# A change to a kernel

A Trainium2 kernel in raw Bass. Each change is traced through the code before it is run; then its result is given, and at the end why.

## The inputs

From the reference program:

~~~python
kernel_name = 'mk_seq_preln_d2_jaxref_r8_4417a1'
~~~

The reference program's inputs, by name, type and shape:

~~~text
L0_attn_x: float32 [2, 1024, 128]
L0_attn_ln1_g: float32 [2, 128]
L0_attn_ln1_b: float32 [2, 128]
L0_attn_ln2_g: float32 [2, 128]
L0_attn_ln2_b: float32 [2, 128]
L0_attn_wq: float32 [2, 128, 128]
L0_attn_bq: float32 [2, 128]
L0_attn_wk: float32 [2, 128, 128]
L0_attn_bk: float32 [2, 128]
L0_attn_wv: float32 [2, 128, 128]
L0_attn_bv: float32 [2, 128]
L0_attn_wo: float32 [2, 128, 128]
L0_attn_w1: float32 [2, 128, 512]
L0_attn_b1: float32 [2, 512]
L0_attn_w2: float32 [2, 512, 128]
L0_ffn_wqkv: float32 [2, 128, 1536]
L0_ffn_q_scale: float32 [2, 64]
L0_ffn_k_scale: float32 [2, 64]
L0_ffn_wo: float32 [2, 512, 128]
L0_ffn_ln_g: float32 [2, 128]
L0_ffn_ln_b: float32 [2, 128]
L0_ffn_w1: float32 [2, 128, 682]
L0_ffn_b1: float32 [2, 682]
L0_ffn_w2: float32 [2, 341, 128]
L0_ffn_b2: float32 [2, 128]
L1_attn_qkv_w: float32 [128, 384]
L1_attn_qkv_b: float32 [384]
L1_attn_rq_w: float32 [128, 32]
L1_attn_rq_b: float32 [32]
L1_attn_rkv_w: float32 [128, 64]
L1_attn_rkv_b: float32 [64]
L1_attn_rout_w: float32 [32, 128]
L1_attn_rout_b: float32 [128]
L1_attn_out_w: float32 [128, 128]
L1_attn_out_b: float32 [128]
L1_attn_gl_w: float32 [8, 1]
L1_attn_gr_w: float32 [8, 1]
L1_ffn_Wr: float32 [128, 64]
L1_ffn_br: float32 [64]
L1_ffn_Wup: float32 [64, 128, 32]
L1_ffn_bup: float32 [64, 32]
L1_ffn_Wgate: float32 [64, 128, 32]
L1_ffn_bgate: float32 [64, 32]
L1_ffn_Wdown: float32 [64, 32, 128]
L1_ffn_bdown: float32 [64, 128]
~~~

## The kernel

This version passes the check below. Parts that the changes do not touch are left out, as marked.

~~~python
from collections import namedtuple
from contextlib import ExitStack
import numpy as np
import concourse.bass as bass
from concourse import mybir
P = 128
T = 2048
SEQ = 1024
NB = T // SEQ
NT = T // P
TPS = SEQ // P
CH = 512
NCH = T // CH
# ... lines 14 to 20 left out
E = 64
EH = 32
# ... lines 23 to 25 left out
EBLK = E * EH // P
# ... lines 27 to 35 left out
ds = bass.ds
def build(nc, a, out):
    ctx = ExitStack()
    with ctx, nc.allow_non_contiguous_dma(reason="biases as columns, one element per partition"):
# ... lines 40 to 44 left out
        def sems(phase, names, stack=ctx):
            if (phase, stack) not in groups:
                groups[phase, stack] = [stack.enter_context(nc.semaphore(f"{phase}_{n}")) for n in names.split()]
            return groups[phase, stack]
        def clear(group):
            nums = sorted(s.num for s in group)
            first = nums[0]
            for n, after in zip(nums, nums[1:] + [None]):
                if after != n + 1:
                    nc.gpsimd.sem_clear(range(first, n + 1))
                    first = after
        def chain(eng, sem, base=0):
# ... lines 57 to 62 left out
        psb = ctx.enter_context(nc.psum_tensor("psb", [P, 8, CH], F32))
        X = sb("X", [P, T])
        H = sb("H", [P, T])
        XL = sb("XL", [P, T])
# ... lines 67 to 73 left out
        bank = [psb[:, i, :] for i in range(8)]
        def cs(c):
            return slice(c * CH, (c + 1) * CH)
# ... lines 77 to 257 left out
        def full_attention(tag, QH, QL, KH, KL, V, scale, result, bias, loads):
            KB = SEQ // P
            units = [(n, h) for n in range(NT) for h in range(2)]
# ... lines 261 to 386 left out
        def window_attention(tag, Q, K, V, VS, masks, prs, pt, scale, weights, dst, first):
# ... lines 388 to 393 left out
            with ExitStack() as st:
# ... lines 395 to 403 left out
                with nc.Block() as block:
# ... lines 405 to 416 left out
                    def _(pe):
# ... lines 418 to 459 left out
                        def project(c):
                            pe.wait_ge(exped, NG - 1 + c // 2)
                            pe.wait_ge(normed, 4 * c + 4)
# ... lines 463 to 479 left out
                    def _(dve):
# ... lines 481 to 487 left out
                        def invert(n):
# ... lines 489 to 491 left out
                            dve.reciprocal(rs[:, n % 2, :], su[:, n % 2, :]).then_inc(inverted, 1)
# ... lines 493 to 497 left out
                        def put(n):
# ... lines 499 to 501 left out
                            dve.tensor_copy(Q[:, j, t:t + CH], bank[6 + n % 2]).then_inc(normed, 1)
# ... lines 503 to 523 left out
                    def _(act):
                        def exp(n):
# ... lines 526 to 528 left out
                            if n >= 2:
                                act.wait_ge(inverted, n - 1)
# ... lines 531 to 534 left out
                        def keep(n):
# ... lines 536 to 538 left out
                            act.activation(pt[:, n % 2, 0:4, :], bank[4].rearrange("p (w n) -> p w n", n=P), ACT.Copy).then_inc(kept_a, 1)
# ... lines 540 to 546 left out
        def local_maxima(tag, Q, KM, masks, ends, first, MT):
            NG = 2 * NT
            g = scored, maxed, split, turned, moved, cleared = sems("maxima", "scored maxed split turned moved cleared")
            with ExitStack() as st:
                mx = sb(f"{tag}_mx", [P, NT, 4, 4], stack=st)
                parts = sb(f"{tag}_parts", [P, 2, 4, 8, 4], BF16, stack=st)
                rest = sb(f"{tag}_rest", [P, 2, 4, 4], stack=st)
# ... lines 554 to 637 left out
        def local_attention(tag, K, QM, VM, MT, masks, minus, ident2, halves, scale, result, bias, acc, ahead):
            NG = 2 * NT
            NP = 2
            g = scored, exped, mixed, cleared, added, parted, joined, swapped, biased, inverted, normed, pooled = sems(
                "local", "scored exped mixed cleared added parted joined swapped biased inverted normed pooled")
            with ExitStack() as st:
# ... lines 644 to 650 left out
                with nc.Block() as block:
                    @block.gpsimd
                    def _(pool):
                        pool.memset(acc, 0.0).then_inc(cleared, 1)
                        for n in range(NT):
# ... lines 656 to 659 left out
                            for i in range(2):
                                if n or i:
                                    pool.wait_ge(joined, 2 * n + i)
                                pool.tensor_tensor(m, x, halves[:, 2 * i:2 * i + 2].unsqueeze(2).broadcast_to([P, 2, P]), ALU.mult).then_inc(parted, 1)
                                pool.wait_ge(parted, 2 * n + i + 1)
                                if n >= 2:
                                    pool.wait_ge(normed, n - 1)
# ... lines 667 to 726 left out
                    def _(dve):
# ... lines 728 to 735 left out
                        def norm(n):
                            own, total = (both[:, n % 2, i, :] for i in range(2))
                            dve.wait_ge(joined, 2 * n + 2)
                            if n:
                                dve.wait_ge(normed, n)
# ... lines 741 to 744 left out
                            dve.reciprocal(sums[:], sums[:]).then_inc(inverted, 1)
                            dve.wait_ge(inverted, n + 1)
                            dve.tensor_tensor(result[:, n * P:(n + 1) * P], own, sums[:], ALU.mult).then_inc(normed, 1)
# ... lines 748 to 772 left out
        def issue(sp, sem, parts):
            for d, s in parts:
                sp.dma_start(d, s).then_inc(sem, 16)
            return 16 * len(parts)
# ... lines 777 to 810 left out
        with ExitStack() as st:
# ... lines 812 to 834 left out
            layer_norm("n0", X, H, loads=lambda sp, sem: issue(sp, sem, attention_weights(0) + [(rot[:], a["c_rot"])]))
            for l in range(LAYERS):
                with ExitStack() as sa:
# ... lines 838 to 844 left out
                    g = loaded, q_rdy, k_rdy, q_out, k_out, q_upper, k_upper, q_rest, k_rest, v_rdy, v_out = sems(
                        "A1", "loaded q_rdy k_rdy q_out k_out q_upper k_upper q_rest k_rest v_rdy v_out", st)
                    with ExitStack() as sc:
                        qf = sb("A_qf", [P, 2, CH], stack=sc)
                        kf = sb("A_kf", [P, 2, CH], stack=sc)
                        def fetch(sp):
                            sp.wait_ge(loaded, issue(sp, loaded, ffn_weights(l)))
                        def multiply(pe, ready, distribute):
                            for c in range(NCH):
                                pe.wait_ge(ready, c + 1)
                                for h in range(HEADS):
# ... lines 856 to 858 left out
                                    pe.matmul(bank[h], wq[:, h, :, :].rearrange("p i d -> p (i d)"), XL[:, cs(c)], start=True, stop=True).then_inc(q_rdy, 1)
                                    if c:
                                        pe.wait_ge(k_out, n - 1)
                                    pe.matmul(bank[2 + h], wk[:, h, :, :].rearrange("p i d -> p (i d)"), XL[:, cs(c)], start=True, stop=True).then_inc(k_rdy, 1)
# ... lines 863 to 868 left out
                        def combine(dve, scale):
                            def rest(n):
# ... lines 871 to 873 left out
                            for c in range(NCH):
                                o = (c * CH) % SEQ
                                for h in range(HEADS):
# ... lines 877 to 881 left out
                                    dve.scalar_tensor_tensor(out=qf[:, h, :], in0=bank[h], scalar=bq[:, h:h + 1],
                                                             in1=rot[:, o:o + CH], op0=ALU.add, op1=ALU.mult).then_inc(q_out, 1)
                                    dve.wait_ge(k_rdy, n + 1)
                                    dve.scalar_tensor_tensor(out=kf[:, h, :], in0=bank[2 + h], scalar=bk[:, h:h + 1],
                                                             in1=rot[:, o:o + CH], op0=ALU.add, op1=ALU.mult).then_inc(k_out, 1)
# ... lines 887 to 896 left out
                        def activate(act, finish):
                            finish(0)
                            finish(1)
                            for c in range(NCH):
                                for h in range(HEADS):
                                    n = 2 * c + h
                                    act.wait_ge(q_out, n + 1)
                                    act.activation(QH[:, h, cs(c)], qf[:, h, :], ACT.Copy).then_inc(q_upper, 1)
                                    act.wait_ge(k_out, n + 1)
                                    act.activation(KH[:, h, cs(c)], kf[:, h, :], ACT.Copy).then_inc(k_upper, 1)
# ... lines 907 to 909 left out
                                act.activation(V3[:, c * 8:(c + 1) * 8, :], bank[4 + c].rearrange("p (g w) -> p g w", w=DH),
                                               ACT.Copy).then_inc(v_out, 1)
                        layer_norm("n1", H, XL, g1[:, 0:1], b1n[:, 0:1],
                                   then=Stage(g, fetch, side, multiply, activate, combine))
                    full_attention("A2", QH, QL, KH, KL, V3, DH ** -0.5, att, bv[:, 0:1],
                                   lambda sp, sem: issue(sp, sem, table_parts(0) + window_weights(0) + [
                                       (mask[:].bitcast(U16), a["c_window"].rearrange("p (v n) -> p v n", v=2))]))
                    project_add("A3", [wo[:]], [att], H)
                g = loaded, hid_rdy, sloped, sig_rdy, hid_out, sum_rdy, added, tabled = sems("A4", "loaded hid_rdy sloped sig_rdy hid_out sum_rdy added tabled", st)
                with ExitStack() as sa:
                    sg = sb("A_sg", [P, 2, CH], stack=sa)
                    hb = sb("A_hb", [P, 2, CH], stack=sa)
                    def fetch(sp):
                        if l + 1 < LAYERS:
                            sp.wait_ge(loaded, issue(sp, loaded, attention_weights(l + 1)))
                    def side(pool):
                        rope_tables(pool, tabled)
                    def multiply(pe, ready, distribute):
                        def down(u):
                            c, j = divmod(u, 4)
                            pe.wait_ge(hid_out, u + 1)
                            last = pe.matmul(bank[4 + c], w2[:, j, :], hb[:, u % 2, :], start=(j == 0), stop=(j == 3))
                            last.then_inc(sum_rdy, 1)
                        for u in range(4 * NCH):
# ... lines 934 to 938 left out
                            pe.matmul(bank[u % 4], w1[:, j * P:(j + 1) * P], XL[:, cs(c)], start=True, stop=True).then_inc(hid_rdy, 1)
# ... lines 940 to 980 left out
        with ExitStack() as st:
            layer_norm("n3", X, H, add=H, shifted=XL)
            for l in range(LAYERS):
                with ExitStack() as sa:
# ... lines 985 to 988 left out
                    g = (loaded, zeroed, staged, made, squared, v_kept, summed, rooted, inv, roped, unit, turned, q_kept, k_kept,
                         dstep, v_moved) = sems("F1", "loaded zeroed staged made squared v_kept summed rooted inv roped unit "
                                                "turned q_kept k_kept dstep v_moved", st)
                    with ExitStack() as sc:
# ... lines 993 to 1009 left out
                        def side(pool):
# ... lines 1011 to 1014 left out
                            def finish(n, o, first):
# ... lines 1016 to 1019 left out
                                pool.tensor_tensor(rs[:, o, :].rearrange("p (h d) -> p h d", d=DH), rs[:, o, :].rearrange("p (h d) -> p h d", d=DH),
                                                   rn[:, o, :].unsqueeze(2).broadcast_to([P, 2 * HEADS, DH]), ALU.mult).then_inc(unit, 1)
# ... lines 1022 to 1063 left out
                        def combine(dve):
                            def rope(n, o, first):
# ... lines 1066 to 1084 left out
                                dve.reciprocal(rn[:, o, :], rn[:, o, :]).then_inc(inv, 1)
# ... lines 1086 to 1090 left out
                        def activate(act, exp):
                            def stage(n, o):
                                act.activation(hst[:, o, :], hs[:, ds(n * P, P)], ACT.Copy).then_inc(staged, 1)
                            def tile(n, o, first, last):
# ... lines 1095 to 1098 left out
                                act.activation(V[:, ds(n, 1), :, :].rearrange("p o h d -> p (o h d)"), bank[4], ACT.Copy).then_inc(v_kept, 1)
# ... lines 1100 to 1103 left out
                            def keep(n):
                                act.wait_ge(turned, n + 1)
                                act.activation(QT[:, :, ds(n * P, P)], bank[5].rearrange("p (j n) -> p j n", n=P), ACT.Copy).then_inc(q_kept, 1)
                                act.activation(KT[:, :, ds(P + n * P, P)], bank[6].rearrange("p (j n) -> p j n", n=P), ACT.Copy).then_inc(k_kept, 1)
# ... lines 1108 to 1129 left out
                g = loaded, drawn, a_rdy, g_rdy, gelu_rdy, hid_out, sum_rdy, added, tabled = sems(
                    "F4", "loaded drawn a_rdy g_rdy gelu_rdy hid_out sum_rdy added tabled", st)
                more = l + 1 < LAYERS
                if not more:
# ... lines 1134 to 1144 left out
                    rows = sb("G_rows", [P, 8], stack=gst)
# ... lines 1146 to 1167 left out
                with ExitStack() as sa:
                    gl = sb("F_gl", [P, 2, CH], stack=sa)
                    hb = sb("F_hb", [P, 2, CH], stack=sa)
                    NJ = len(FFN_BLOCKS)
                    NU = NCH * NJ
                    def fetch(sp):
                        if more:
                            issue(sp, drawn, table_parts(l + 1))
                            sp.wait_ge(loaded, issue(sp, loaded, window_weights(l + 1)))
                        else:
                            sp.wait_ge(loaded, issue(sp, loaded, g_weights()))
# ... lines 1179 to 1193 left out
                    def multiply(pe, ready, distribute):
                        def down(u):
                            c, j = divmod(u, NJ)
                            m = FFN_BLOCKS[j][1]
                            pe.wait_ge(hid_out, u + 1)
                            pe.matmul(bank[4 + c], F_w2[0:m, j, :], hb[0:m, u % 2, :], start=(j == 0), stop=(j == NJ - 1)).then_inc(sum_rdy, 1)
                        for u in range(NU):
# ... lines 1201 to 1206 left out
                            pe.matmul(psb[0:m, 2 * (u % 2), :], F_w1[:, FFN_HID + o:FFN_HID + o + m], XL[:, cs(c)], start=True, stop=True).then_inc(g_rdy, 1)
                            pe.matmul(psb[0:m, 2 * (u % 2) + 1, :], F_w1[:, o:o + m], XL[:, cs(c)], start=True, stop=True).then_inc(a_rdy, 1)
# ... lines 1209 to 1259 left out
        LH = 4
        LD = LH * DH
        LT = H
        with ExitStack() as st:
            with ExitStack() as sa:
# ... lines 1265 to 1270 left out
                g = loaded, qk_rdy, q_out, k_out, v_rdy, v_out, masked = sems("G1", "loaded qk_rdy q_out k_out v_rdy v_out masked", st)
# ... lines 1272 to 1277 left out
                def multiply(pe, ready, distribute):
                    for c in range(NCH):
                        o = 3 * (c % 2)
                        pe.wait_ge(ready, c + 1)
                        for i, out_ in enumerate((q_out, k_out)):
                            if c >= 2:
                                pe.wait_ge(out_, c - 1)
                            pe.matmul(bank[o + i], wqkv[:, i * P:(i + 1) * P], XL[:, cs(c)], start=True, stop=True).then_inc(qk_rdy, 1)
# ... lines 1286 to 1307 left out
                def activate(act, finish):
                    for c in range(NCH):
# ... lines 1310 to 1315 left out
                        for j in range(4):
                            own = VM[:, 4 * c + j, :].rearrange("p (h n) -> p h n", h=4)[:, :, 0:P].rearrange("p h (q n) -> p h q n", q=4)[:, :, :, 0:DH]
                            act.activation(own, psb[:, o + 2, j * P:(j + 1) * P].rearrange("p (q h d) -> p h q d", q=4, h=4), ACT.Copy).then_inc(v_out, 1)
# ... lines 1319 to 1337 left out
            g = (rq_rdy, proj, rq_out, keyed, valued, scored, maxed, split, turned, moved, rescored, exped, mixed,
                 inverted, normed, emptied) = sems(
                "G3", "rq_rdy proj rq_out keyed valued scored maxed split turned moved rescored exped mixed "
                "inverted normed emptied", st)
            with ExitStack() as sa, nc.Block() as block:
# ... lines 1343 to 1348 left out
                rest = sb("G_lrest", [P, 2, NT, LH], stack=sa)
# ... lines 1350 to 1359 left out
                def _(dve):
# ... lines 1361 to 1363 left out
                    dve.tensor_tensor(rkz[:, :, :, :], rk[:, :].rearrange("p (b l) -> p b l", b=NB).unsqueeze(2).broadcast_to([P, NB, LH, LAT]),
                                      rows[:, 0:LH].unsqueeze(1).unsqueeze(3).broadcast_to([P, NB, LH, LAT]), ALU.mult).then_inc(keyed, 1)
                    dve.wait_ge(proj, 2)
                    dve.tensor_tensor(rvz[:, :, :, :], psb[:, 6, 0:NB * LD].rearrange("p (b n) -> p b n", b=NB).unsqueeze(2).broadcast_to([P, NB, 2, LD]),
                                      own[:, :, :].unsqueeze(1).broadcast_to([P, NB, 2, LD]), ALU.mult).then_inc(valued, 1)
# ... lines 1369 to 1379 left out
                    dve.tensor_copy(parts[:, :, 2, :], rest[:, 1, :, :]).then_inc(split, 1)
# ... lines 1381 to 1385 left out
                    dve.reciprocal(inv[:], bank[1]).then_inc(inverted, 1)
                    dve.wait_ge(inverted, 1)
                    dve.tensor_tensor(LO[:], bank[0], inv[:], ALU.mult).then_inc(normed, 1)
                    dve.wait_ge(normed, 1)
                    dve.tensor_scalar(LO[:], LO[:], brkv[:, 1:2], None, ALU.add).then_inc(normed, 1)
                    dve.wait_ge(normed, 2)
# ... lines 1392 to 1460 left out
            g = rem_rdy, rem, gate_rdy, gate, diff, prod, mixd, out_rdy, added = sems("G4", "rem_rdy rem gate_rdy gate diff prod mixd out_rdy added", st)
# ... lines 1462 to 1515 left out
        PAIRS = EBLK // 2
        with ExitStack() as st:
            wr = sb("M_wr", [P, E], stack=st)
            br = sb("M_br", [P, E], stack=st)
# ... lines 1520 to 1525 left out
            rden = sb("M_rden", [P, 2 * NT], stack=st)
            wd = sb("M_wd", [P, 2, P], stack=st)
            sel = sb("M_sel", [P, 2, P], stack=st)
            def up_weights(b, o):
                return [(wu[:, o, :].rearrange("p (e h) -> p e h", h=EH), a["L1_ffn_Wup"][ds(4 * b, 4)].rearrange("e d h -> d e h")),
                        (wg[:, o, :].rearrange("p (e h) -> p e h", h=EH), a["L1_ffn_Wgate"][ds(4 * b, 4)].rearrange("e d h -> d e h")),
                        (bu[:, o:o + 1], a["L1_ffn_bup"].rearrange("e (h o) -> (e h) o", o=1)[ds(b * P, P), :]),
                        (bg[:, o:o + 1], a["L1_ffn_bgate"].rearrange("e (h o) -> (e h) o", o=1)[ds(b * P, P), :])]
            def down_weights(b, o):
                return [(wd[:, o, :], a["L1_ffn_Wdown"][ds(4 * b, 4)].rearrange("e h d -> (e h) d")),
                        (sel[:, o, :], a["c_select"][:, ds(b * P, P)])]
            def issue(sp, sem, parts):
                for d, s in parts:
                    sp.dma_start(d, s).then_inc(sem, 16)
                return 16 * len(parts)
            layer_norm("n6", X, XL, loads=lambda sp, sem: issue(
                sp, sem, [(wr[:], a["L1_ffn_Wr"]), (br[:], a["L1_ffn_br"].rearrange("(o e) -> o e", o=1).broadcast_to([P, E])),
                          (qi[:], a["c_ranks"].rearrange("p (o n) -> p o n", o=2)), (tri[:], a["c_before"])] + up_weights(0, 0) + up_weights(1, 1)))
            hall = sb("M_hall", [P, EBLK * T], stack=st)
            SAB = sb("M_SAB", [P, 2, SEQ], stack=st)
            FSF = SAB[0:E, :, :].rearrange("p a n -> p (a n)")
# ... lines 1547 to 1558 stand in the diff
                while k:
                    half_steps.append((p, k))
                    k //= 2
                p *= 2
            NHS = len(half_steps)
            ends_to = np.cumsum([0] + [int(k != p) for p, k in half_steps]).tolist()
            full_steps, k = [], SEQ // 2
            while k >= GROUP:
# ... lines 1567 to 1578 left out
            NU = EBLK * NCH
            TAIL = 5
            SLOTS = 12
# ... lines 1582 to 1585 left out
            with ExitStack() as sa, nc.Block() as block:
                ST = sb("M_ST", [P, SEQ], stack=sa)
                FAB = sb("M_FAB", [P, 3, SEQ], stack=sa)
                raw_gates = sb("M_gates", [P, SLOTS - 6, CH], stack=sa)
                lg = FAB[:, 2, :].rearrange("p (t e) -> p t e", e=E)
                Gb = psb[:, 4:8, :].rearrange("p a n -> p (a n)")
                less_b = SAB[:, :, :].rearrange("p a n -> p (a n)").bitcast(BF16).rearrange("p (a n) -> p a n", a=2)
                tied_b = sb("M_tied", [P, 2, P], BF16, stack=sa)
                onesb = sb("M_onesb", [P, 1], BF16, stack=sa)
                onesf = sb("M_onesf", [P, 1], stack=sa)
# ... lines 1596 to 1601 stand in the diff
                Gc = sb("M_Gc", [P, NT], stack=sa)
                fewer = sb("M_fewer", [P, NT], stack=sa)
                picks = sb("M_picks", [P, NT], stack=sa)
                need = sb("M_need", [P, 8], stack=sa)
                def hall_of(u):
                    b, c = divmod(u, NCH)
                    return hall[:, b * T + c * CH:b * T + (c + 1) * CH]
                def late_gate(u):
# ... lines 1610 to 1613 left out
                    return FAB[:, 2, cs(k - 4)] if k < 6 else raw_gates[:, k - 6, :]
                def wait_read(engine, n):
                    engine.wait_ge(gated, min(n, FIRST))
                    if n > FIRST:
                        engine.wait_ge(copied, n - FIRST)
                @block.sync
                def _(sp):
                    issue(sp, load[2], up_weights(2, 2))
                    issue(sp, loaded, [(bd[0:E, :], a["L1_ffn_bdown"]), (bd[E:P, :], a["L1_ffn_bdown"])] + down_weights(0, 0) + down_weights(1, 1))
                    for b in range(3, EBLK):
# ... lines 1624 to 1633 stand in the diff
                            sp.wait_ge(closed, 1)
                        else:
                            sp.wait_ge(normed, 4 * c)
                        sp.dma_start(o[:, 4 * c:4 * c + 4, :], H[:, cs(c)].rearrange("p (j n) -> p j n", n=P)).then_inc(stored, 16)
                    sp.wait_ge(stored, 16 * NCH)
                @block.tensor
                def _(pe):
                    def unit(u):
# ... lines 1642 to 1647 left out
                        elif u == 1:
                            pe.wait_ge(soft, 3)
                        elif u:
                            pe.wait_ge(kept, u - 1)
                        pe.matmul(bank[k], wu[:, b % 3, :], XL[:, cs(c)], start=True, stop=True).then_inc(up_rdy, 1)
                        if ahead[u] is not None:
                            wait_read(pe, ahead[u] + 1)
                        pe.matmul(bank[k + 1], wg[:, b % 3, :], XL[:, cs(c)], start=True, stop=True).then_inc(gate_rdy, 1)
                    for h in range(2):
                        for t in range(TPS):
                            last = pe.matmul(psb[:, h, t * E:(t + 1) * E], XL[:, (h * TPS + t) * P:(h * TPS + t + 1) * P], wr[:], start=True, stop=True)
# ... lines 1659 to 1661 left out
                    for h in range(2):
                        pe.wait_ge(scored, h + 1)
                        for t in range(TPS):
                            last = pe.transpose(psb[0:E, 2 + 2 * h + t // 4, (t % 4) * P:(t % 4 + 1) * P], lg[:, h * TPS + t, :], ident[:])
# ... lines 1666 to 1670 left out
                    for k in reversed(range(NCH)):
                        for n in range(4 * k, 4 * k + 4):
                            last = pe.transpose(Gb[:, n * P:(n + 1) * P], Gc[:, n:n + 1].broadcast_to([P, P]), ident[:])
                        last.then_inc(spread, 1)
                    for i, m in enumerate(reversed(range(NT))):
# ... lines 1676 to 1696 left out
                    def idle_products(n):
                        for _ in range(n):
                            pe.matmul(bank[1], fold[:], XL[:, 0:CH], start=True, stop=True)
                    pe.wait_ge(rstep, 7)
                    pe.matmul(psb[:, 0, 2:3], fold[:], need[:, 3:4], start=True, stop=True).then_inc(folded, 1)
                    idle_products(2)
                    pe.wait_ge(rstep, 10)
# ... lines 1704 to 1736 stand in the diff
                        for t in range(NT):
                            if t % 4 == 0:
                                pe.wait_ge(rest, t // 4 + 1)
                            fs = FS2[:, t * P:(t + 1) * P]
                            pe.matmul(psb[:, 4 + t // 4, t % 4 * P:(t % 4 + 1) * P], fs.bitcast(F32), bd[:],
                                      start=(t % 4 == 0), stop=False, skip_group_check=True)
# ... lines 1743 to 1752 stand in the diff
                        b, c = divmod(u, NCH)
                        act.wait_ge(up_rdy, u + 1)
                        act.activation(hall[:, b * T + c * CH:b * T + (c + 1) * CH], bank[pair_bank[u]], ACT.Silu, bias=bu[:, b % 3:b % 3 + 1]).then_inc(silu, 1)
                        if u >= FIRST:
                            act.wait_ge(gate_rdy, u + 1)
                            if u - FIRST >= SLOTS:
                                act.wait_ge(joined, u - FIRST - SLOTS + 1)
# ... lines 1760 to 1763 left out
                    halves = [psb[0:E, 2 + 2 * h:4 + 2 * h, :].rearrange("p a n -> p (a n)") for h in range(2)]
                    unit(0)
                    act.wait_ge(turned, 1)
                    act.activation(SAB[0:E, 0, :], halves[0], ACT.Copy).then_inc(lower, 1)
                    act.activation(ST[0:E, :], halves[0], ACT.Copy).then_inc(kept, 1)
                    unit(1)
                    act.wait_ge(upper, 1)
                    act.activation(ST[E:P, :], halves[1], ACT.Copy).then_inc(kept, 1)
                    unit(2)
                    for i, (p, k) in enumerate(half_steps):
                        _, _, e = views(SAB[:, i % 2, :], p, k)
                        _, _, d = views(SAB[:, 1 - i % 2, :], p, k)
                        if e is not None:
# ... lines 1777 to 1779 left out
                            act.activation(d, e, ACT.Copy).then_inc(ended, 1)
# ... lines 1781 to 1783 left out
                    for c in range(NCH):
                        act.wait_ge(xturned, c + 1)
                        act.activation(X[:, cs(c)], bank[2], ACT.Copy).then_inc(xkept, 1)
                    for u in range(NU - TAIL, NU):
                        unit(u)
                    act.wait_ge(built, 6)
                    act.activation(ones2[:], onesf[:, 0:1].broadcast_to([P, 2]), ACT.Copy)
                    act.wait_ge(loaded, 16 * 6)
                    for o in range(2):
                        act.activation(selr[:, o, :], sel[:, o, :], ACT.Copy).then_inc(picked, 1)
# ... lines 1794 to 1804 stand in the diff
                    for t in range(4):
                        act.activation(H[:, t * P:(t + 1) * P], psb[:, 4, t * P:(t + 1) * P], ACT.Identity,
                                       scale=rden[:, 2 * t:2 * t + 1]).then_inc(inverted, 1)
                @block.gpsimd
                def _(pool):
                    pool.memset(onesf[:], 1.0)
                    pool.memset(onesb[:], 1.0)
                    step = chain(pool, built)
                    step(pool.memset(carry[:], 0.0))
                    for r in range(2):
                        rows = slice(r * E, (r + 1) * E)
                        for h in range(2):
                            step(pool.tensor_copy(fold[rows, h * E:(h + 1) * E], ident[rows, rows]))
                    pool.tensor_copy(carry[0:E, E:P], ident[0:E, 0:E]).then_inc(built, 1)
                    pool.wait_ge(spread, 1)
                    for u in range(FIRST, NU):
                        pool.wait_ge(copied, u - FIRST + 1)
                        pool.tensor_tensor(hall_of(u), hall_of(u), late_gate(u), ALU.mult).then_inc(joined, 1)
                    pool.wait_ge(joined, NU - FIRST)
                    pool.wait_ge(xkept, 1)
                    pool.wait_ge(inverted, 6)
                    pool.tensor_tensor(H[:, cs(0)], H[:, cs(0)], X[:, cs(0)], ALU.add).then_inc(closed, 1)
                @block.vector
                def _(dve):
                    def unit(u):
# ... lines 1830 to 1832 left out
                        h = hall_of(u)
# ... lines 1834 to 1839 left out
                    spreads = [t.unsqueeze(2).broadcast_to([P, TPS, E]) for t in tops]
                    step = chain(dve, soft)
                    for h in range(2):
                        dve.wait_ge(logit, h + 1)
                        step(dve.tensor_tensor(halves[h], psb[:, h, :].rearrange("p (t e) -> p t e", e=E),
                                               br[:, :].unsqueeze(1).broadcast_to([P, TPS, E]), ALU.add))
# ... lines 1846 to 1853 left out
                    dve.tensor_scalar(SAB[E:P, 0, :], psb[0:E, 4:6, :].rearrange("p a n -> p (a n)"), -1.0, None, ALU.mult).then_inc(upper, 1)
# ... lines 1855 to 1882 left out
                    for h in range(2):
                        for o in range(2):
                            last = dve.tensor_copy(Gc[o * E:(o + 1) * E, h * TPS:(h + 1) * TPS],
                                                   G[h * E:(h + 1) * E, :].rearrange("p (m o) -> p m o", o=2)[:, :, o])
# ... lines 1887 to 1891 left out
                    for i, m in enumerate(reversed(range(NT))):
# ... lines 1893 to 1897 left out
                        dve.tensor_scalar(less_b[:, m % 2, m * P:T], Gb[:, m * P:T], s, None, ALU.is_le, ALU.add, accum_out=fewer[:, m:m + 1]).then_inc(less, 1)
# ... lines 1899 to 1903 left out
                    w1, w2, w3 = (FAB[:, i, :] for i in range(3))
# ... lines 1905 to 1918 left out
                    step(dve.tensor_tensor_scan(w3, onesf[:, 0:1].broadcast_to([P, SEQ]), w2, 0.0, ALU.mult, ALU.add))
                    dve.wait_ge(folded, 3)
                    step(dve.scalar_tensor_tensor(out=need[:, 0:1], in0=need[:, 1:2], scalar=float(GROUP), in1=psb[:, 0, 4:5],
                                                  op0=ALU.mult, op1=ALU.subtract))
                    step(dve.scalar_tensor_tensor(out=w3, in0=w3, scalar=need[:, 0:1], in1=w2, op0=ALU.is_le, op1=ALU.mult))
                    step(dve.tensor_tensor(w1, w1, w3, ALU.add))
                    for h in range(2):
                        r = slice(h * E, (h + 1) * E)
                        dve.tensor_tensor(FSF[:, h * SEQ:(h + 1) * SEQ], w1[r, :], ST[r, :], ALU.mult).then_inc(chosen, 1)
                    for c in range(NCH):
                        dve.wait_ge(split, c + 1)
# ... lines 1930 to 1952 stand in the diff
                        if t % 4 == 0:
                            dve.wait_ge(down_n, EBLK * NCH - NCH + t // 4 + 1)
                        dve.scalar_tensor_tensor(out=H[:, t * P:(t + 1) * P], in0=psb[:, 4 + t // 4, t % 4 * P:(t % 4 + 1) * P],
                                                 scalar=rden[:, 2 * t:2 * t + 1], in1=X[:, t * P:(t + 1) * P],
                                                 op0=ALU.mult, op1=ALU.add).then_inc(normed, 1)
def constants():
    f = np.float32
# ... lines 1960 to 1963 left out
    first, second = np.tile(np.cos(rad), (1, 2)), np.tile(np.sin(rad), (1, 2))
    rot = np.ones((SEQ, 64), f)
    rot[:, :32] = second + first * np.where(np.arange(32) % 2 == 0, f(-1), f(1))
    c["c_rot"] = np.ascontiguousarray(np.tile(rot, (1, 2)).T)
# ... lines 1968 to 1972 left out
    base = ((half + f(0.4 * 64)) / f(1.4 * 64)).astype(f)
    sc = (base[None, :] ** ((t - SEQ // 2) / f(32))[:, None]).astype(f)
# ... lines 1975 to 2034 left out
~~~

## The check

Each version is built for the chip and then run in the instruction-level simulator with its race detector on. The run must end, and the outputs must be finite and agree with the reference within bounds. A version can fail by a data race, a semaphore race, a deadlock, NaN or inf, wrong values, a read of memory that it has not written, or a refusal by the build. The simulator fills memory that was never written with NaN and refuses most reads of bytes that still belong to an earlier tile. The race detector takes semaphore waits and drains, with what follows from them, as order. Queue order serves between TensorE's matmuls and transposes, except in the row-tile case below; on another engine it does not order a compute instruction's write after an earlier compute instruction's read, whatever the distance. It also counts as data races, when nothing orders them, two engines on one PSUM bank and 32-partition quadrant, reads included; two matmuls from different row tiles of one tiling mode into one bank and quadrant; and two Pool instructions in which different Q7 cores both read or both write the same 16 partitions, the cores being counted from each operand's start partition. A wait on an engine's compute instruction covers its earlier compute instructions. Most reads of SBUF or PSUM bytes last written under another tensor's name are refused, padding included.

## Change 1, to the kernel above

~~~diff
--- before.py
+++ after.py
@@ -1547,12 +1547,15 @@
             FS2 = sb("M_FS2", [P, T], F32R, stack=st)
             g = (loaded, load0, load1, load2, up_rdy, gate_rdy, silu, gated, built, logit, soft, shifted, exped, scored, turned, lower, upper, kept,
                  compared, ended, summed, spread, less, tied, counted, rstep, folded, chosen, split, rest, copied, joined, xturned, xkept,
-                 down0, down1, picked, fs_rdy, hid, down_n, totalled, inverted, normed, closed, stored) = sems(
+                 down0, down1, written, rows0, rows1, rows2, rows3, picked, fs_rdy, hid, down_n, totalled, inverted, normed, closed, stored) = sems(
                 "M0", "loaded load0 load1 load2 up_rdy gate_rdy silu gated built logit soft shifted exped scored turned lower upper kept "
                 "compared ended summed spread less tied counted rstep folded chosen split rest copied joined xturned xkept "
-                "down0 down1 picked fs_rdy hid down_n totalled inverted normed closed stored", st)
+                "down0 down1 written rows0 rows1 rows2 rows3 picked fs_rdy hid down_n totalled inverted normed closed stored", st)
             load = (load0, load1, load2)
             down_load = (down0, down1)
+            rows_load = (rows0, rows1, rows2, rows3)
+            fs_rows = nc.dram_tensor("m_fs_rows", [E, T], F32, kind="Internal").ap()
+            SPREAD = 2
             half_steps, p = [], 1
             while p < SEQ:
                 k = p
@@ -1596,6 +1599,14 @@
                 fold, carry = centres
                 selr = sb("M_selr", [P, 2, P], F32R, stack=sa)
                 hb = raw_gates[:, 0:2, :]
+                row_slots = [raw_gates[:, 2:5, :].rearrange("p a n -> p (a n)"), XL[:, CH:T],
+                             FAB[:, :, :].rearrange("p a n -> p (a n)")[:, 0:3 * CH], FAB[:, :, :].rearrange("p a n -> p (a n)")[:, 3 * CH:6 * CH]]
+                def rows_landed(b):
+                    return 64 * len([v for v in range(SPREAD, b + 1) if v % 4 == b % 4])
+                def selects_to(b):
+                    return NCH * min(b, SPREAD) + max(b - SPREAD, 0)
+                def select_bank(b, c):
+                    return b % 2 if b >= SPREAD else c % 2
                 m1 = sb("M_m1", [P, NT], stack=sa)
                 G = sb("M_G", [P, NT], stack=sa)
                 Gm = sb("M_Gm", [P, NT], stack=sa)
@@ -1624,10 +1635,21 @@
                         wait_read(sp, (b - 2) * NCH)
                         issue(sp, load[b % 3], up_weights(b, b % 3))
                     sp.wait_ge(loaded, 16 * 6)
-                    with sp.Fori(1, PAIRS) as i:
-                        for o in range(2):
-                            sp.wait_ge(down_n, (2 * i + o - 1) * NCH)
-                            issue(sp, down_load[o], down_weights(2 * i + o, o))
+                    sp.wait_ge(chosen, 2)
+                    sp.dma_start(fs_rows, FSF).then_inc(written, 16)
+                    sp.wait_ge(written, 16)
+                    def rows(b):
+                        for e in range(4):
+                            sp.dma_start(row_slots[b % 4][32 * e:32 * e + 32, :], fs_rows[4 * b + e:4 * b + e + 1, CH:T].broadcast_to([EH, T - CH])).then_inc(rows_load[b % 4], 16)
+                    sp.wait_ge(fs_rdy, 1)
+                    for b in range(SPREAD, EBLK):
+                        if b == SPREAD:
+                            rows(b)
+                            rows(b + 1)
+                        sp.wait_ge(down_n, (b - 1) * NCH)
+                        issue(sp, down_load[b % 2], down_weights(b, b % 2))
+                        if b + 2 < EBLK:
+                            rows(b + 2)
                     o = out.rearrange("b (n p) d -> p (b n) d", p=P)
                     for c in range(NCH):
                         if c == 0:
@@ -1704,33 +1726,24 @@
                     pe.matmul(psb[:, 0, 4:5], fold[:], need[:, 5:6], start=True, stop=False)
                     pe.matmul(psb[:, 0, 4:5], carry[:], need[:, 6:7], start=False, stop=True).then_inc(folded, 1)
                     idle_products(6)
-                    def select(u, c, o):
-                        pe.matmul(bank[c % 2], selr[:, o, :], FS2[:, cs(c)], start=True, stop=True).then_inc(fs_rdy, 1)
-                    def down(u, c, o):
-                        pe.wait_ge(hid, u + 1)
+                    def select(b, c):
+                        if c == 0:
+                            pe.wait_ge(picked, b + 1)
+                        if b == 0:
+                            pe.wait_ge(rest, c + 1)
+                        if b >= SPREAD:
+                            pe.wait_ge(hid, NCH * (b - 2) + 1 if b - 2 >= SPREAD else NCH * SPREAD - 1 + b % 2)
+                        elif b or c >= 2:
+                            pe.wait_ge(hid, NCH * b + c - 1)
+                        pe.matmul(bank[select_bank(b, c)], selr[:, b % 2, :], FS2[:, cs(c)], start=True, stop=True).then_inc(fs_rdy, 1)
+                    def down(b, c):
+                        if c == 0 and b >= 2:
+                            pe.wait_ge(down_load[b % 2], (b // 2) * 2 * 16)
+                        pe.wait_ge(hid, NCH * b + c + 1)
                         for j in range(4):
-                            last = pe.matmul(psb[:, 4 + c, j * P:(j + 1) * P], hb[:, c % 2, j * P:(j + 1) * P], wd[:, o, :],
+                            last = pe.matmul(psb[:, 4 + c, j * P:(j + 1) * P], hb[:, c % 2, j * P:(j + 1) * P], wd[:, b % 2, :],
                                              start=False, stop=True, skip_group_check=True)
                         last.then_inc(down_n, 1)
-                    def pair(i, first):
-                        for o in range(2):
-                            for c in range(NCH):
-                                u = (2 * i + o) * NCH + c
-                                if c == 0:
-                                    pe.wait_ge(picked, 2 * i + o + 1)
-                                if first and o == 0:
-                                    pe.wait_ge(rest, c + 1)
-                                if not (first and o == 0 and c < 2):
-                                    pe.wait_ge(hid, u - 1)
-                                select(u, c, o)
-                                if first and u == 1:
-                                    base()
-                                if c:
-                                    down(u - 1, c - 1, o)
-                                elif not (first and o == 0):
-                                    down(u - 1, NCH - 1, 1 - o)
-                                if c == 0 and not first:
-                                    pe.wait_ge(down_load[o], i * 2 * 16)
                     def base():
                         pe.wait_ge(loaded, 16 * 6)
                         pe.wait_ge(xkept, NCH)
@@ -1743,10 +1756,19 @@
                         for t in range(NT):
                             last = pe.matmul(psb[:, 2, 2 * t:2 * t + 2], FS2[:, t * P:(t + 1) * P], ones2[:], start=True, stop=True)
                         last.then_inc(totalled, 1)
-                    pair(0, True)
-                    with pe.Fori(1, PAIRS) as i:
-                        pair(i, False)
-                    down(EBLK * NCH - 1, NCH - 1, 1)
+                    units = [(b, c) for b in range(EBLK) for c in range(NCH)]
+                    select(0, 0)
+                    select(0, 1)
+                    base()
+                    for u, (b, c) in enumerate(units):
+                        if b < SPREAD:
+                            if u + 2 < NCH * SPREAD:
+                                down(b, c)
+                                select(*units[u + 2])
+                                continue
+                        if c == 2 and b + 1 >= SPREAD and b + 1 < EBLK:
+                            select(b + 1, 0)
+                        down(b, c)
                 @block.scalar
                 def _(act):
                     def unit(u):
@@ -1794,11 +1816,10 @@
                     for c in range(NCH):
                         act.wait_ge(chosen, c // 2 + 1)
                         act.activation(FS2[0:E, cs(c)], FSF[:, cs(c)], ACT.Copy).then_inc(split, 1)
-                    with act.Fori(1, PAIRS) as i:
-                        for o in range(2):
-                            act.wait_ge(down_load[o], i * 2 * 16)
-                            act.wait_ge(fs_rdy, (2 * i + o - 1) * NCH)
-                            act.activation(selr[:, o, :], sel[:, o, :], ACT.Copy).then_inc(picked, 1)
+                    for b in range(2, EBLK):
+                        act.wait_ge(down_load[b % 2], (b // 2) * 2 * 16)
+                        act.wait_ge(fs_rdy, selects_to(b - 1))
+                        act.activation(selr[:, b % 2, :], sel[:, b % 2, :], ACT.Copy).then_inc(picked, 1)
                     act.wait_ge(joined, NU - FIRST)
                     act.wait_ge(inverted, 2)
                     act.wait_ge(down_n, EBLK * NCH - NCH + 1)
@@ -1930,23 +1951,23 @@
                         if c % 2 == 0:
                             dve.wait_ge(chosen, c // 2 + 1)
                         dve.tensor_tensor(FS2[E:P, cs(c)], FSF[:, cs(c)], FS2[0:E, cs(c)], ALU.subtract).then_inc(rest, 1)
-                    def pair(i, first):
-                        for o in range(2):
-                            for c in range(NCH):
-                                u = (2 * i + o) * NCH + c
-                                dve.wait_ge(fs_rdy, u + 1)
-                                if not (first and o == 0 and c < 2):
-                                    dve.wait_ge(down_n, u - 1)
-                                dve.tensor_tensor(hb[:, c % 2, :], hall[:, ds((2 * i + o) * T + c * CH, CH)], bank[c % 2],
-                                                  ALU.mult).then_inc(hid, 1)
-                                if first and u == 3:
-                                    dve.wait_ge(totalled, 1)
-                                    dve.tensor_scalar(rden[:], psb[:, 2, 0:2 * NT], 1e-6, None, ALU.add).then_inc(inverted, 1)
-                                    dve.wait_ge(inverted, 1)
-                                    dve.reciprocal(rden[:], rden[:]).then_inc(inverted, 1)
-                    pair(0, True)
-                    with dve.Fori(1, PAIRS) as i:
-                        pair(i, False)
+                    for b in range(EBLK):
+                        for c in range(NCH):
+                            u = NCH * b + c
+                            if u >= 2:
+                                dve.wait_ge(down_n, u - 1)
+                            if b < SPREAD or c == 0:
+                                dve.wait_ge(fs_rdy, selects_to(b) + c + 1)
+                                fs = bank[select_bank(b, c)]
+                            else:
+                                dve.wait_ge(rows_load[b % 4], rows_landed(b))
+                                fs = row_slots[b % 4][:, (c - 1) * CH:c * CH]
+                            dve.tensor_tensor(hb[:, c % 2, :], hall_of(u), fs, ALU.mult).then_inc(hid, 1)
+                            if u == 3:
+                                dve.wait_ge(totalled, 1)
+                                dve.tensor_scalar(rden[:], psb[:, 2, 0:2 * NT], 1e-6, None, ALU.add).then_inc(inverted, 1)
+                                dve.wait_ge(inverted, 1)
+                                dve.reciprocal(rden[:], rden[:]).then_inc(inverted, 1)
                     dve.wait_ge(inverted, 2)
                     dve.wait_ge(xkept, NCH)
                     for t in range(4, NT):
~~~

### Trace

1. Hunks in order.
 - Semaphores `written, rows0..rows3`, DRAM tensor `fs_rows` [64, 2048] F32, `SPREAD = 2`.
 - `row_slots` (views of `raw_gates`, `XL`, `FAB`), `rows_landed`, `selects_to`, `select_bank`.
 - SP: writes `FSF` to DRAM, reads broadcast rows back; its `Fori` becomes a static loop.
 - PE: `select`/`down` rewritten; from block 2 only chunk 0 is selected through PSUM.
 - PE main order, with `base()` after two selects.
 - ACT: `selr` refill loop unrolled, waiting `selects_to(b - 1)`.
 - DVE: unrolled `hid` loop that takes its factor from a bank or a row slot.

2. Names and sizes. `EBLK` = 64*32/128 = 16. The tuple order `down0 down1 written rows0 rows1 rows2 rows3 picked` matches the string. `raw_gates` holds `SLOTS - 6` = 6 rows: `hb` takes 0 and 1, slot 0 takes 2 to 4. `FAB` flat is 3072 elements: slots 2 and 3 take 0..1535 and 1536..3071. `XL[:, CH:T]` is 1536 wide. Every slot is 3*CH. No SBUF is added. The semaphore total over all phases cannot be formed from the printed lines; five more is small.

3. Values. Partition 32e+h belongs to expert 4b+e, as `up_weights` lays out `(e h)`. `rows(b)` copies `fs_rows[4 * b + e, CH:T]` into partitions 32e..32e+31. DVE chunk c reads `(c - 1) * CH` of the slot, which is token column c*CH. The old path summed the rounded part and the remainder of `FSF`; the new one carries `FSF` itself. The numbers agree.

4. Does the DRAM round trip order itself? `sp.wait_ge(chosen, 2)` covers both DVE writes of `FSF`. The store increments `written` by 16, and `sp.wait_ge(written, 16)` precedes every read. The Trainium skill says a dependent DMA must wait for the earlier one's full completion increment, since a shared queue does not order them; that wait is here. Afterwards ACT and DVE only read `FSF`.

5. Is `FAB` free when `rows(2)` and `rows(3)` land? The DVE readers of `w1..w3` precede `chosen` 2. The lg transposes on PE precede select(0,0), hence `fs_rdy` 1. Late gates occupy `FAB[:, 2, ...]`, read by Pool. A Pool wait is not printed on this path. However, `w3` overwrites all of `FAB[:, 2, :]` on DVE, and the passing DVE loop reads every `hall` chunk with no `joined` wait inside it, so the order on `joined` must be established in left-out lines ahead of the first `hid`, on DVE or on PE ahead of select. If on DVE it must precede the loop; the printed stretch from the scan to `chosen` and `rest` shows none, so it comes before `chosen`. If on PE, it is covered by `sp.wait_ge(fs_rdy, 1)`. The same order frees `raw_gates` rows 2 to 4.

6. Is `XL` free? `idle_products` reads `XL[:, 0:CH]`, outside the slot. The unit matmuls read all of `XL`. `rows(5)` is issued at SP b=3 after `down_n` >= 8, and those downs follow all unit matmuls on PE, so they are covered.

7. Slot reuse. `rows(b + 2)` waits `down_n` >= 4(b-1), meaning all downs through block b-2. Those waited on `hid` of block b-2, the slot's last reader. For b=4: `down_n` 12, slot 2, last read by block 2. Last: b=13 issues `rows(15)` after `down_n` 48, slot 3, last read by block 11. Closed.

8. Row semaphores. One block adds 4*16 = 64. `rows_landed(2)` = 64, `rows_landed(4)` = 64 (v starts at 2), `rows_landed(6)` = 128. Could the second generation meet the first wait? `rows(6)` needs `down_n` 12, which follows DVE's wait of 64 for block 2. No shared flight.

9. Select counts. PE issues (0,0), (0,1), base, then down(u), select(u+2) for u=0..5, giving 8 selects. At u=6 select(2,0) is the 9th, and `selects_to(2)+1` = 9. At u=10 select(3,0) is the 10th; the formula gives 10. For b=15: 8+13+1 = 22, matching 8+14 in all.

10. Banks. select(0,2) waits hid 1, the reader of bank 0; select(1,3) waits hid 6, the reader u=5 of bank 1. select(2,0) goes to bank 0, last read at u=6, and waits 7+0 = 7. select(3,0) goes to bank 1, last read at u=7, and waits 8. select(4,0) goes to bank 0, last read at u=8, and waits 4*2+1 = 9. select(15,0): bank 1, last read by block 13's u=52, waits 53. The first writes of banks 0 and 1 wait `rest` 1 and 2, which follow DVE's read of `psb[:, 0, 4:5]`. No collision.

11. `selr` and weights. ACT for b=2 waits `fs_rdy` 4 (all of block 0), b=3 waits 8, b=4 waits 9 = select(2,0), the last reader of that half. `down_load` receives 32 per block: waits 32 for b=2 and 3, 64 for b=4. SP refills `wd` and `sel` half b%2 after downs through b-2; picked, then select, then hid, then down puts ACT's read of `sel` before that.

12. Is there a cycle? At u=6 PE has `down_n` 6. select(2,0) needs picked 3, which needs `fs_rdy` 4 and the weights SP issues after `down_n` 4; it also needs hid 7, which needs `down_n` 5 and `fs_rdy` 7. All are already reachable. DVE u=8 needs `down_n` 7 and `fs_rdy` 9, issued before down(1,2). At u=14 select(4,0) needs weights after `down_n` 12, with 14 downs issued. DVE u=3 waits `totalled`, signalled in `base()` before down(0,0). The last trip selects nothing, and `down_n` ends at 64, which the closing waits expect.

13. `hb[:, c % 2]` at unit u waits `down_n` u-1, the down of unit u-2. `tensor_tensor` from two SBUF inputs starting at partition 0 has no quadrant mismatch.

14. Weighing: the riskiest access is the DMA of rows into `FAB`, gated by `chosen` 2 and `sp.wait_ge(fs_rdy, 1)`. No printed line yields a race, a cycle or a wrong value. The remaining doubt lies in the left-out `joined` wait and the semaphore total. The forecast is a pass.

Verdict before the run: it passes the check (chance of passing: 84 in 100).

### Result

The version passed the check. It also gave the right result on a Trainium2 chip.

## Why change 1 passed

A near version failed with a data race:

~~~text
PsumBankConflict: PSUM bank conflict (core 0): PE WRITE(psb) and the earlier DVE READ(psb) both use PSUM bank 0, partitions 0-31, and nothing orders them: the earlier instruction is DVE instruction #1360 and engine PE is only synchronized with DVE instructions through #1359.
Prior Instruction I-16062 : DVE TensorTensor wait:S[M0_fs_rdy]>=7 out=[dt.float32@M_gates_set:[[3072, 128], [1, 512]]] in=[dt.float32@M_hall_set+3072:[[32768, 128], [1, 512]], dt.float32@psb_set:[[4096, 128], [1, 512]]] op=AluOpType.mult  update:S[M0_hid]++1
[cut]
~~~

From that version to this one:

~~~diff
--- before.py
+++ after.py
@@ -1733,5 +1733,5 @@
                             pe.wait_ge(rest, c + 1)
                         if b >= SPREAD:
-                            pe.wait_ge(hid, NCH * (b - 2) + (1 if b - 2 >= SPREAD else NCH - 1 + b % 2))
+                            pe.wait_ge(hid, NCH * (b - 2) + 1 if b - 2 >= SPREAD else NCH * SPREAD - 1 + b % 2)
                         elif b or c >= 2:
                             pe.wait_ge(hid, NCH * b + c - 1)
~~~

The tightest place is the hand-over of PSUM banks 0 and 1 from the four-chunk blocks to the one-select blocks. `select(2,0)` writes bank 0, whose last reader is DVE unit u=6 (block 1, chunk 2). PE issues it at u=6 ahead of `down(1,2)`, so the downs already issued have waited only for `hid` 6. The new wait `NCH * SPREAD - 1 + b % 2` gives 7 for b=2, exactly that reader, and 8 for b=3, the reader u=7 of bank 1. From b=4 on, `NCH * (b - 2) + 1` names the chunk-0 product two blocks earlier.

The near version's expression gave 0 + 3 + 0 = 3 for b=2, and 8 for b=3. The blamed instruction waits `M0_fs_rdy` >= 7 and reads `hall` at 3072 = 2048 + 2*512: it is u=6. PE was synchronized through #1359, which fits `hid` 6 at u=5, one short of #1360. The message states the rule: PE and DVE on one bank and quadrant need an order. The Trainium skill also calls such an overlap a hardware error. The near version's behaviour on a chip: not run. This version also gave the right result on a chip.

The trace in hindsight. The forecast was right. Step 10 decided it: it computes 7 for `select(2,0)` against the reader u=6, and 8 for `select(3,0)` against u=7, and the first of these is precisely the wait the near version had too low. Recounted, the figures in steps 7 to 9, 11 and 12 hold too. Step 5 rested on left-out lines: it inferred where Pool's `joined` is awaited before `FAB` and `raw_gates` are overwritten. Step 2 could not total the semaphores. The pass settles both for this build and this simulator run. Step 14 picked the row DMA into `FAB` as riskiest, while the near run broke at the bank hand-over.

To carry over. When a loop changes its PSUM bank rule partway (here `c % 2` to `b % 2`), compute the wait of the first write under the new rule against the last reader under the old one, for each bank separately.
